# Splitting the attention output normalisation between the Scalar and Vector engines, with a new completion semaphore and a re-spaced schedule of score-segment turns

A Trainium2 kernel in raw Bass, reviewed for correctness before it was run.

## The reference

~~~python
import numpy as np
import jax
import jax.numpy as jnp
def _softmax(x, axis=-1):
    return jax.nn.softmax(x, axis=axis)
def _gelu(x):
    return jax.nn.gelu(x, approximate=True)
def _silu(x):
    return jax.nn.silu(x)
def _sigmoid(x):
    return jax.nn.sigmoid(x)
def _layernorm(x, axis=-1, eps=1e-05):
    m = jnp.mean(x, axis=axis, keepdims=True)
    v = jnp.var(x, axis=axis, keepdims=True)
    return (x - m) / jnp.sqrt(v + eps)
def _scatter_add(tgt, idx, src, axis=0):
    return tgt.at[idx].add(src)
def _segment_sum(src, seg, n):
    return jax.ops.segment_sum(src, seg, n)
kernel_name = 'mk_flamingo_gated_d1_seqx_r8_6fd95e'
def setup_inputs(seed: int=0):
    np.random.seed(seed)
    _w = jnp.asarray
    def _rec_inputs():
        import jax
        import jax.numpy as jnp
        _rk = jax.random.key(seed)
        x = -0.0003929 + 0.9999 * jax.random.normal(jax.random.fold_in(_rk, 1), (32, 56, 256), jnp.float32)
        _lenS = 56 - jax.random.randint(jax.random.fold_in(_rk, 7), (32,), 0, max(1, 56 // 4) + 1, jnp.int32)
        _lenS2 = 1500 - jax.random.randint(jax.random.fold_in(_rk, 8), (32,), 0, max(1, 1500 // 4) + 1, jnp.int32)
        _ctx_1024P = jax.random.normal(jax.random.fold_in(_rk, 11), (32, 16, 128), jnp.float32)
        _ctx_1024c = jax.random.dirichlet(jax.random.fold_in(_rk, 511), 0.3 * jnp.ones((16,), jnp.float32), (32, 1500))
        _ctx_1024t = jnp.einsum('bsk,bkd->bsd', _ctx_1024c, _ctx_1024P)
        _ctx_1024t = _ctx_1024t * jax.lax.rsqrt(jnp.mean(jnp.square(_ctx_1024t)) + 1e-12) * 0.953939
        ctx_1024 = -0.000494167 + 1.00018 * (_ctx_1024t + 0.3 * jax.random.normal(jax.random.fold_in(_rk, 611), (32, 1500, 128), jnp.float32))
        _validS = jnp.arange(56)[None, :] < _lenS[:, None]
        _validS2 = jnp.arange(1500)[None, :] < _lenS2[:, None]
        _causal = jnp.tril(jnp.ones((56, 56), dtype=bool))
        mask_BxS2_bf1 = jnp.ones((32, 1500), dtype=bool)
        _g = jax.random.normal(jax.random.fold_in(_rk, 9001), (2, 1), jnp.float32)
        _g = jnp.sign(_g) * jnp.maximum(jnp.abs(_g), 1.0) + (_g == 0) * 1.0
        g_xattn = _g[0]
        g_ffn = _g[1]
        return (x, ctx_1024, mask_BxS2_bf1, g_xattn, g_ffn)
    x, ctx_1024, mask_BxS2_bf1, g_xattn, g_ffn = _rec_inputs()
    def _L0_xattn_setup():
        import jax, jax.numpy as jnp
        import numpy as np
        N_HEADS = 16
        N_KV_HEADS = 8
        HEAD_DIM = 128
        D_TEXT = 256
        D_VISION = 128
        GROUPS = N_HEADS // N_KV_HEADS
        key = jax.random.key(seed)
        ks = jax.random.split(key, 6)
        B, T_text, T_vis = (4, 256, 72)
        text_hidden = jax.random.normal(ks[0], (B, T_text, D_TEXT), dtype=jnp.float32)
        vision_tokens = jax.random.normal(ks[1], (B, T_vis, D_VISION), dtype=jnp.float32)
        vision_mask = jnp.ones((B, T_vis), dtype=bool)
        s = 0.02
        Wq = jax.random.normal(ks[2], (D_TEXT, N_HEADS * HEAD_DIM), dtype=jnp.float32) * s
        Wk = jax.random.normal(ks[3], (D_VISION, N_KV_HEADS * HEAD_DIM), dtype=jnp.float32) * s
        Wv = jax.random.normal(ks[4], (D_VISION, N_KV_HEADS * HEAD_DIM), dtype=jnp.float32) * s
        Wo = jax.random.normal(ks[5], (N_HEADS * HEAD_DIM, D_TEXT), dtype=jnp.float32) * s
        return {'text_hidden': text_hidden, 'vision_tokens': vision_tokens, 'vision_mask': vision_mask, 'Wq': Wq, 'Wk': Wk, 'Wv': Wv, 'Wo': Wo}
    _L0_xattn_all = _L0_xattn_setup()
    _L0_xattn_in = {k: v for k, v in _L0_xattn_all.items() if k in ('Wq', 'Wk', 'Wv', 'Wo')}
    del _L0_xattn_all
    def _L0_ffn_setup():
        import jax, jax.numpy as jnp
        import numpy as np
        E = 8
        K = 2
        DIM = 256
        INTER = 176
        N_SHARED = 2
        STD = 0.02
        key = jax.random.key(seed)
        ks = jax.random.split(key, 9)
        B, S = (2, 256)
        return {'x': jax.random.normal(ks[0], (B, S, DIM), dtype=jnp.float32), 'gate_w': jax.random.normal(ks[1], (E, DIM), dtype=jnp.float32) * STD, 'router_bias': jnp.zeros((E,), dtype=jnp.float32), 'W1': jax.random.normal(ks[2], (E, DIM, INTER), dtype=jnp.float32) * STD, 'W3': jax.random.normal(ks[3], (E, DIM, INTER), dtype=jnp.float32) * STD, 'W2': jax.random.normal(ks[4], (E, INTER, DIM), dtype=jnp.float32) * STD, 'sw1': jax.random.normal(ks[5], (N_SHARED * INTER, DIM), dtype=jnp.float32) * STD, 'sw3': jax.random.normal(ks[6], (N_SHARED * INTER, DIM), dtype=jnp.float32) * STD, 'sw2': jax.random.normal(ks[7], (DIM, N_SHARED * INTER), dtype=jnp.float32) * STD}
    _L0_ffn_all = _L0_ffn_setup()
    _L0_ffn_in = {k: v for k, v in _L0_ffn_all.items() if k in ('gate_w', 'router_bias', 'W1', 'W3', 'W2', 'sw1', 'sw3', 'sw2')}
    del _L0_ffn_all
    return {'x': x, 'ctx_1024': ctx_1024, 'mask_BxS2_bf1': mask_BxS2_bf1, 'g_xattn': g_xattn, 'g_ffn': g_ffn, 'L0_xattn_Wq': _L0_xattn_in['Wq'], 'L0_xattn_Wk': _L0_xattn_in['Wk'], 'L0_xattn_Wv': _L0_xattn_in['Wv'], 'L0_xattn_Wo': _L0_xattn_in['Wo'], 'L0_ffn_gate_w': _L0_ffn_in['gate_w'], 'L0_ffn_router_bias': _L0_ffn_in['router_bias'], 'L0_ffn_W1': _L0_ffn_in['W1'], 'L0_ffn_W3': _L0_ffn_in['W3'], 'L0_ffn_W2': _L0_ffn_in['W2'], 'L0_ffn_sw1': _L0_ffn_in['sw1'], 'L0_ffn_sw3': _L0_ffn_in['sw3'], 'L0_ffn_sw2': _L0_ffn_in['sw2']}
def reference(x, ctx_1024, mask_BxS2_bf1, g_xattn, g_ffn, L0_xattn_Wq, L0_xattn_Wk, L0_xattn_Wv, L0_xattn_Wo, L0_ffn_gate_w, L0_ffn_router_bias, L0_ffn_W1, L0_ffn_W3, L0_ffn_W2, L0_ffn_sw1, L0_ffn_sw3, L0_ffn_sw2):
    import jax
    import jax.numpy as jnp
    def _L0_xattn_ref(text_hidden, vision_tokens, vision_mask, Wq, Wk, Wv, Wo):
        import jax, jax.numpy as jnp
        import numpy as np
        N_HEADS = 16
        N_KV_HEADS = 8
        HEAD_DIM = 128
        D_TEXT = 256
        D_VISION = 128
        GROUPS = N_HEADS // N_KV_HEADS
        B, T_text, _ = text_hidden.shape
        T_vis = vision_tokens.shape[1]
        scale = jnp.float32(np.sqrt(HEAD_DIM))
        q = (text_hidden @ Wq).reshape(B, T_text, N_HEADS, HEAD_DIM).transpose(0, 2, 1, 3)
        k = (vision_tokens @ Wk).reshape(B, T_vis, N_KV_HEADS, HEAD_DIM).transpose(0, 2, 1, 3)
        v = (vision_tokens @ Wv).reshape(B, T_vis, N_KV_HEADS, HEAD_DIM).transpose(0, 2, 1, 3)
        k = jnp.repeat(k, GROUPS, axis=1)
        v = jnp.repeat(v, GROUPS, axis=1)
        scores = jnp.einsum('bhtd,bhsd->bhts', q, k) / scale
        mask = vision_mask[:, None, None, :]
        scores = jnp.where(mask, scores, -jnp.inf)
        attn = jax.nn.softmax(scores, axis=-1)
        attn = jnp.nan_to_num(attn, nan=0.0)
        out = jnp.einsum('bhts,bhsd->bhtd', attn, v)
        out = out.transpose(0, 2, 1, 3).reshape(B, T_text, N_HEADS * HEAD_DIM)
        return out @ Wo
    def _L0_ffn_ref(x, gate_w, router_bias, W1, W3, W2, sw1, sw3, sw2):
        import jax, jax.numpy as jnp
        import numpy as np
        E = 8
        K = 2
        DIM = 256
        INTER = 176
        N_SHARED = 2
        STD = 0.02
        B, S, D = x.shape
        X = x.reshape(-1, D)
        T = X.shape[0]
        logits = jnp.einsum('td,ed->te', X, gate_w)
        scores = jax.nn.sigmoid(logits)
        sel = scores + router_bias[None, :]
        _, idx = jax.lax.top_k(sel, K)
        w = jnp.take_along_axis(scores, idx, axis=1)
        w = w / jnp.clip(jnp.sum(w, axis=-1, keepdims=True), 1e-12)
        gate_full = jnp.zeros((T, E), dtype=w.dtype).at[jnp.arange(T)[:, None], idx].set(w)
        h1 = jnp.einsum('td,edh->eth', X, W1)
        h3 = jnp.einsum('td,edh->eth', X, W3)
        y = jnp.einsum('eth,ehd->etd', jax.nn.silu(h1) * h3, W2)
        out = jnp.einsum('etd,te->td', y, gate_full)
        shared = jnp.einsum('th,dh->td', jax.nn.silu(jnp.einsum('td,hd->th', X, sw1)) * jnp.einsum('td,hd->th', X, sw3), sw2)
        out = out + shared
        return out.reshape(B, S, D)
    x = x + jnp.tanh(g_xattn[0]) * _L0_xattn_ref(_layernorm(x, axis=-1), ctx_1024, mask_BxS2_bf1, L0_xattn_Wq, L0_xattn_Wk, L0_xattn_Wv, L0_xattn_Wo)
    x = x + jnp.tanh(g_ffn[0]) * _L0_ffn_ref(_layernorm(x, axis=-1), L0_ffn_gate_w, L0_ffn_router_bias, L0_ffn_W1, L0_ffn_W3, L0_ffn_W2, L0_ffn_sw1, L0_ffn_sw3, L0_ffn_sw2)
    return x
_drawn_inputs = setup_inputs
def setup_inputs(seed=0):
    import zlib
    import numpy as np
    out = dict(_drawn_inputs(seed))
    spreads = {'L0_ffn_router_bias': (0.0, 0.8)}
    factors = {'L0_xattn_Wq': 8.0,
     'L0_xattn_Wk': 8.0,
     'L0_ffn_gate_w': 7.545,
     'L0_ffn_W1': 6.131,
     'L0_ffn_W3': 6.076,
     'L0_ffn_W2': 6.059,
     'L0_ffn_sw1': 3.061,
     'L0_ffn_sw3': 3.027,
     'L0_ffn_sw2': 3.028}
    for name, (base, spread) in spreads.items():
        noise = np.random.default_rng([zlib.crc32(name.encode()), seed]).standard_normal(out[name].shape)
        drawn = base * np.exp(spread * noise) if base else spread * noise
        out[name] = jnp.asarray(drawn.astype(out[name].dtype))
    for name, factor in factors.items():
        out[name] = (out[name] * factor).astype(out[name].dtype)
    return out
~~~

## The kernel before

This version passed the check below.

Parts that the change does not touch are left out, as marked.

~~~python
from contextlib import ExitStack
import concourse.bass as bass
from concourse import mybir
F32, F16, BF16, U8 = mybir.dt.float32, mybir.dt.float16, mybir.dt.bfloat16, mybir.dt.uint8
ACT = mybir.ActivationFunctionType
ALU = mybir.AluOpType
AX = mybir.AxisListType
B, T, D = 32, 56, 256
S, DV = 1500, 128
H, KV, DH = 16, 8, 128
E, TOPK, INTER, NSH = 8, 2, 176, 352
NC = 12
SP = S // NC
Q = H * T
NQ = Q // 128
HALF = Q // 2
NSEG, SEG = 3, S // 3
GB = 8
G = B // GB
GT = GB * T
NT, TT = 4, GT // 4
KD = D // 128
HID = E * INTER + NSH
NH = -(-HID // 128)
HLAST = HID - (NH - 1) * 128
VC = DV + 1
CUT = 512 - 3 * VC
EPS = 1e-5
MASKED = -1e30
WS = 64.0
NS = 256.0
LOW = 32
NPB = 4
LAG = 3
SEG_SLOTS = [(), (2, 3), (0, 2), (0, 2), (0, 2), (0, 2), (0, 2, 3), (0, 2), (0, 2), (0, 2, 3), (0,), ()]
OUT_SLOTS, MAX_SLOT, ROW_SLOTS = ((4, 1), (5, 1)), (11, 0), ((11, 2), (11, 3))
KEY_STEPS = {(0, 0): ("ct", 0), (0, 2): ("mask", 0), (1, 2): ("ct", 1), (2, 2): ("mask", 1), (3, 2): ("ct", 2),
             (4, 2): ("mask", 2), (6, 2): ("c", 0)}
POOL_CT, POOL_C = 4, 7
N_SEG = NQ * NSEG
N_M, N_O = N_SEG + 1 + len(ROW_SLOTS), len(OUT_SLOTS)
FIRST = [("seg", j) for j in range(N_SEG)] + [("max", 0), ("row", 0), ("row", 1)]
TURNS_AROUND = [(1, 0), (0, 1)] + [(1, 1)] * 11 + [(0, 0)] * (-(-(E * INTER + NSH) // 128) - 13)
assert sum(a + b for a, b in TURNS_AROUND) == N_M
def turn_plan(has_next, has_last):
    plan, n = [[[] for _ in range(4)] for _ in range(NC)], 0
    for k in range(NC):
        for slot in SEG_SLOTS[k] if has_next else ():
            plan[k][slot].append(("seg", n))
            n += 1
    assert n == (N_SEG if has_next else 0)
    if has_next:
        plan[MAX_SLOT[0]][MAX_SLOT[1]].append(("max", 0))
        for j, (k, slot) in enumerate(ROW_SLOTS):
            plan[k][slot].append(("row", j))
    if has_last:
# ... lines 57 to 59 left out
def build(nc, x, ctx, ctxT, mask, maskT, g_xattn, g_ffn, wqT, wkT, wvT, wo, gateT, rbias, w1, w3, w2, ident, pick,
          expand, before, low, out):
    with ExitStack() as stack:
        def sb(name, shape, dt):
            return stack.enter_context(nc.sbuf_tensor(name, shape, dt))
        def ps(name, shape, dt):
            return stack.enter_context(nc.psum_tensor(name, shape, dt))
        def sem(name):
            return stack.enter_context(nc.semaphore(name))
        sc_ps = [ps(f"sc_ps{i}", [128, 2, 512], F32) for i in range(2)]
        o_ps = ps("o_ps", [128, 2, 512], F32)
        a_ps = ps("a_ps", [128, 2, 512], F32)
        m_hl = [sb(f"m_{p}", [128, KD, H, 128], F16) for p in ("hi", "lo")]
# ... lines 73 to 89 left out
        q_st = sb("q_st", [128, 2, 2, Q], F16)
        c_f = sb("c_f", [128, NC, DV], F32)
        ct_f = sb("ct_f", [128, S], F32)
        mask_u8 = sb("mask_u8", [128, S], U8)
        keys = sb("keys", [128, 2, 2 * S + NC * (VC + DV)], F16)
        ct = [[keys[:, u, p * S:(p + 1) * S] for p in range(2)] for u in range(2)]
        cv = [keys[:, u, 2 * S:].rearrange("p (c n) -> p c n", c=NC) for u in range(2)]
# ... lines 97 to 110 left out
        den = sb("den", [128, NQ], F32)
        rden = sb("rden", [128, NQ], F32)
        o_f = sb("o_f", [128, NQ, DV], F32)
        xg = sb("xg", [128, NT, D], F32)
        xn = sb("xn", [128, NT, D], F32)
        max_junk = [xn[:, 2 * a:2 * a + 2, :].rearrange("p t d -> p (t d)")[:, 0:SEG] for a in range(2)]
        xt_f = o_f[:, :, :].rearrange("p j d -> p (j d)").rearrange("p (k n) -> p k n", k=KD)
        xt_hl = [sb(f"xt_{p}", [128, KD, GT], F16) for p in ("hi", "lo")]
        x_next = p_f[:, :, :].rearrange("p u n -> p (u n)")[:, 0:NT * D].rearrange("p (t n) -> p t n", t=NT)
# ... lines 120 to 149 left out
        mix_used = sem("mix_used")
        w_hi = sem("w_hi")
        w_ready = sem("w_ready")
        th_ready = sem("th_ready")
        gates_ready = sem("gates_ready")
        ctx_in = sem("ctx_in")
        staged = [sem(f"staged{u}") for u in range(2)]
        mask_ready = sem("mask_ready")
        ct_hi_ready = sem("ct_hi_ready")
        c_hi_ready = sem("c_hi_ready")
        split_done = sem("split_done")
        scored = sem("scored")
        shifted = sem("shifted")
        p_hi_ready = sem("p_hi_ready")
        p_f_ready = sem("p_f_ready")
        p_ready = sem("p_ready")
        summed = sem("summed")
        a_full = sem("a_full")
        a_used = sem("a_used")
        neg_ready = sem("neg_ready")
        o_ready = sem("o_ready")
        ot_hi = sem("ot_hi")
        dve_m = sem("dve_m")
        dve_o = sem("dve_o")
        x_next_in = sem("x_next_in")
        x_in = sem("x_in")
        ln_step = sem("ln_step")
        ln_sd = sem("ln_sd")
        ln_rstd = sem("ln_rstd")
        xn_ready = sem("xn_ready")
        xt_full = sem("xt_full")
        xt_hi_ready = sem("xt_hi_ready")
        xt_ready = sem("xt_ready")
        q_full = sem("q_full")
        q_hi_ready = sem("q_hi_ready")
        q_ready = sem("q_ready")
        proj_full = sem("proj_full")
        proj_copied = sem("proj_copied")
        proj_back = sem("proj_back")
        x2_ready = sem("x2_ready")
        logits_full = sem("logits_full")
        r_exp_ready = sem("r_exp_ready")
        r_step = sem("r_step")
# ... lines 193 to 207 left out
        wq_f = room1[:, 0:H * D].rearrange("p (h n) -> p h n", h=H)
        wk_f = room1[:, H * D:H * D + KV * DV].rearrange("p (h n) -> p h n", h=KV)
        wo_f = room2[:, 0:H * D].rearrange("p (h n) -> p h n", h=H)
        wv_f = room2[:, H * D:H * D + KV * DV].rearrange("p (h n) -> p h n", h=KV)
        w1_f = room3[:, 0:KD * HID].rearrange("p (k n) -> p k n", k=KD)
        w3_f = room4[:, 0:KD * HID].rearrange("p (k n) -> p k n", k=KD)
        w2_f = room2[:, 0:NH * D].rearrange("p (t n) -> p t n", t=NH)
        banks = [sc_ps[0][:, 0, :], sc_ps[0][:, 1, :], sc_ps[1][:, 0, :], sc_ps[1][:, 1, :]]
        ROOT_AT, TURN_X_AT, LOGITS_AT, ROUTER_AT = 2, 7, 11, 14
        W1_AT, W3_AT, W2_AT = 24, 4, 10
        a_banks = [a_ps[:, 0, :], a_ps[:, 1, :]]
        ffn_bank = [o_ps[:, 1, :]]
        N_CONSTS = 9
        N_ZERO = 6
        N_MIX = 2 * H
# ... lines 223 to 229 left out
        def turns_before(g, i):
            return g * ((N_M + N_O) * GB) + (i * (N_M + N_O) + (N_M if isinstance(i, int) and i == 0 else N_M - N_O))
        STEPS_M = 2
        def ln_of(g, has_next):
# ... lines 234 to 251 left out
        def _(sp):
# ... lines 253 to 270 left out
            sp.dma_start(w2_f[0:HLAST, NH - 1, :], w2[(NH - 1) * 128:HID, :]).then_inc(w2_in, 16)
            def batch(g, i, u, v, first, last):
                b = g * GB + i
                sp.wait_ge(split_done, b * 2 + 1)
# ... lines 275 to 281 left out
                sp.wait_ge(q_ready, g * H + H)
                if not first:
                    sp.wait_ge(scored, b * NC - NC + 1)
                sp.dma_start(q_st[:, u, :, :], q_all[:, bass.ds(i, 1), :, :].rearrange("p b u q -> p (b u) q")
# ... lines 286 to 290 left out
        def _(pool):
# ... lines 292 to 299 left out
            for u in range(2):
                last = nc.gpsimd.memset(cv[u][:, :, DV:VC], 1.0)
            last.then_inc(zeroed, 1)
            pool.wait_ge(zeroed, N_ZERO)
# ... lines 304 to 306 left out
            def split_c(b, u):
                pool.wait_ge(c_hi_ready, b + 1)
                nc.gpsimd.tensor_tensor(cv[u][0:SP, :, VC:], c_f[0:SP, :, :], cv[u][0:SP, :, 0:DV], ALU.subtract
                                        ).then_inc(split_done, 1)
            def batch(g, i, u, v, first, last):
                b = g * GB + i
                for k in range(NC):
                    pool.wait_ge(p_f_ready, b * NC + k + 1)
                    nc.gpsimd.tensor_tensor(p_hl[0:SP, k % NPB, 1, :], p_f[0:SP, k % 2, :], p_hl[0:SP, k % NPB, 0, :],
                                            ALU.subtract).then_inc(p_ready, 1)
                    if not last and k == POOL_CT:
                        split_ct(b + 1, 1 - u)
                    if not last and k == POOL_C:
                        split_c(b + 1, 1 - u)
            run = body_loop(pool, batch)
# ... lines 322 to 326 left out
        def _(act):
# ... lines 328 to 331 left out
            def split_x(n, keep_f, to=xt_hl):
                for k in range(KD):
                    act.wait_ge(xt_full, n * KD + k + 1)
                    if keep_f:
                        nc.scalar.activation(xt_f[:, k, :], o_ps[:, k, 0:GT], ACT.Copy)
                    nc.scalar.activation(to[0][:, k, :], o_ps[:, k, 0:GT], ACT.Copy).then_inc(xt_hi_ready, 1)
            def split_ct(b, u, first, s):
                if s == 0:
                    act.wait_ge(ctx_in, b * 64 + 64)
                    if not first:
                        act.wait_ge(scored, b * NC - NC + 1)
                at = slice(s * SEG, (s + 1) * SEG)
                nc.scalar.activation(ct[u][0][:, at], ct_f[:, at], ACT.Copy).then_inc(ct_hi_ready, 1)
            def split_c(b, u, first):
                if not first:
                    act.wait_ge(summed, b * NC - NC)
                nc.scalar.activation(cv[u][0:SP, :, 0:DV], c_f[0:SP, :, :], ACT.Copy).then_inc(c_hi_ready, 1)
            def masks(b, u, s):
                if s == 0:
                    act.wait_ge(neg_ready, b + 1)
                if s == NSEG - 1:
                    nc.scalar.activation(mask_c[0:SP, u, :], mask_n[0:SP, :], ACT.Copy, scale=-MASKED, bias=MASKED)
                at = slice(s * SEG, (s + 1) * SEG)
                nc.scalar.activation(mask_b[:, at], mask_u8[:, at], ACT.Copy, scale=-MASKED, bias=MASKED
                                     ).then_inc(mask_ready, 1)
            def out_turn(b, j, turn, a):
                lo, hi = (0, 512) if j == 0 else (512, Q)
                act.wait_ge(a_full, turn)
                nc.scalar.activation(q_all[:, bass.ds(b[1], 1), 0, lo:hi].rearrange("p b q -> p (b q)"),
                                     a_ps[:, a, 0:hi - lo], ACT.Copy).then_inc(ot_hi, 1)
            def batch(g, i, u, v, first, last):
                b = g * GB + i
                plan = turn_plan(not last, not first)
                turn, base = [0], turns_before(g, i)
                def fill(k, slots):
                    for kind, j in sum([plan[k][slot] for slot in slots], []):
                        turn[0] += 1
                        if kind == "out":
                            out_turn((b, i - 1), j, base + turn[0], (turn[0] - 1) % 2)
                def next_keys(k, step):
                    kind, s = KEY_STEPS.get((k, step), ("", 0)) if not last else ("", 0)
                    if kind == "ct":
                        split_ct(b + 1, 1 - u, first, s)
                    elif kind == "mask":
                        masks(b + 1, 1 - u, s)
                    elif kind == "c":
                        split_c(b + 1, 1 - u, first)
                for k in range(NC):
                    if first and k == 3:
                        act.wait_ge(stored, g * 16 + 16)
                        act.dma_start(xg[0:TT, :, :], x[bass.ds(g * GT, GT), :].rearrange("(t p) n -> p t n", p=TT)
                                      ).then_inc(x_in, 16)
                    n = b * NC + k
                    fill(k, (0, 1))
                    next_keys(k, 0)
                    act.wait_ge(shifted, n + 1)
                    if not (first and k < NPB):
                        act.wait_ge(summed, n - NPB + 1)
                    scores = sc_ps[k % 2][0:SP, :, 0:HALF]
                    nc.scalar.activation(p_hl[0:SP, k % NPB, 0, :].rearrange("p (a n) -> p a n", a=2), scores,
                                         ACT.Exp).then_inc(p_hi_ready, 1)
                    next_keys(k, 1)
                    if not (first and k < 2):
                        act.wait_ge(p_ready, n - 1)
                    nc.scalar.activation(p_f[0:SP, k % 2, :].rearrange("p (a n) -> p a n", a=2), scores,
                                         ACT.Exp).then_inc(p_f_ready, 1)
                    fill(k, (2, 3))
                    next_keys(k, 2)
            def load_next(g):
                act.dma_start(x_next[0:TT, :, :], x[bass.ds(g * GT, GT), :].rearrange("(t p) n -> p t n", p=TT)
                              ).then_inc(x_next_in, 16)
            def queries(g, heads=range(H)):
                for h in heads:
                    act.wait_ge(q_full, g * H + h + 1)
                    nc.scalar.activation(q_all[:, :, 0, h * T:(h + 1) * T],
                                         banks[h % 4][:, 0:GT].rearrange("p (b t) -> p b t", b=GB), ACT.Copy,
                                         scale=1 / WS).then_inc(q_hi_ready, 1)
            def first_keys(b0):
                for s in range(NSEG):
                    split_ct(b0, 0, True, s)
                    masks(b0, 0, s)
                split_c(b0, 0, True)
            run = body_loop(act, batch)
            def group(g, has_next):
                run(g)
                b_last, ln_next, ln_own = g * GB + GB - 1, *ln_of(g, has_next)
                for j in range(N_O):
                    out_turn((b_last, GB - 1), j, (g + 1) * ((N_M + N_O) * GB) - N_O + j + 1, j)
                if has_next:
                    load_next(g + 1)
                    root(ln_next)
                    first_keys(g * GB + GB)
                for k in range(KD):
                    act.wait_ge(proj_full, g * KD + k + 1)
                    nc.scalar.activation(proj_t[:, k, :], banks[k][:, 0:GT], ACT.Copy).then_inc(proj_copied, 1)
                    if k == 0 and has_next:
                        split_x(ln_next, False, xt_next_hl)
                if has_next:
                    queries(g + 1, range(0, ROOT_AT))
                root(ln_own)
                if has_next:
                    queries(g + 1, range(ROOT_AT, TURN_X_AT))
                split_x(ln_own, True)
                if has_next:
                    queries(g + 1, range(TURN_X_AT, ROUTER_AT))
                act.wait_ge(logits_full, g + 1)
                nc.scalar.activation(r_exp[0:TT, :, :].rearrange("p t e -> p (t e)"), a_ps[0:TT, 0, 0:NT * E], ACT.Exp,
                                     scale=-1.0).then_inc(r_exp_ready, 1)
                if has_next:
                    queries(g + 1, range(ROUTER_AT, H))
                for j in range(NH):
                    act.wait_ge(h_full, g * NH + j + 1)
                    if j >= 2:
                        act.wait_ge(h_step, (g * NH + j - 2) * 3 + 1)
                    nc.scalar.activation(s_f[:, j % 2, :], sc_ps[j % 2][:, 0, 0:GT], ACT.Silu, scale=1 / WS
                                         ).then_inc(silu_ready, 1)
                act.wait_ge(y_ready, g * NT + NT + 1)
                act.dma_start(out[bass.ds(g * GT, GT), :].rearrange("(t p) n -> p t n", p=TT), xg[0:TT, :, :]
                              ).then_inc(stored, 16)
            def high_of_w(w, w_f):
                nc.scalar.activation(w, w_f, ACT.Copy, scale=WS).then_inc(w_hi, 1)
            load_next(0)
            root(0)
            for n in range(N_MIX):
                if n == W1_AT:
                    act.wait_ge(w1_in, 16)
                    high_of_w(w1_hl[0][:, :, 0:HID], w1_f)
                (hi, _), scale = mix_out(n)
                act.wait_ge(mix_made, n + 1)
                nc.scalar.activation(hi, mix_ps(n), ACT.Copy, scale=scale).then_inc(mix_hi, 1)
            act.wait_ge(consts_in, 16 * N_CONSTS)
            nc.scalar.activation(gates_th[:, :], gates_in[:, :], ACT.Tanh).then_inc(th_ready, 1)
# ... lines 464 to 478 left out
        def _(dve):
# ... lines 480 to 490 left out
            def layer_norm(n, src, meanwhile=lambda: None):
# ... lines 492 to 505 left out
                for t in range(NT):
                    nc.vector.tensor_scalar(xn[0:TT, t, :], src[0:TT, t, :], mv[0:TT, t, 0:1], rstd[0:TT, t:t + 1],
                                            ALU.subtract, ALU.mult).then_inc(xn_ready, 1)
            def split_x(n, to=xt_hl):
                for k in range(KD):
                    dve.wait_ge(xt_hi_ready, n * KD + k + 1)
                    nc.vector.tensor_tensor(to[1][:, k, :], o_ps[:, k, 0:GT], to[0][:, k, :], ALU.subtract
                                            ).then_inc(xt_ready, 1)
            def queries(g, heads=range(H)):
                for h in heads:
                    dve.wait_ge(q_hi_ready, g * H + h + 1)
                    at = slice(h * T, (h + 1) * T)
                    nc.vector.scalar_tensor_tensor(q_all[:, :, 1, at],
                                                   banks[h % 4][:, 0:GT].rearrange("p (b t) -> p b t", b=GB), 1 / WS,
                                                   q_all[:, :, 0, at], ALU.mult, ALU.subtract).then_inc(q_ready, 1)
            def seg(b, n, turn, bank, a):
                s, j = n // NQ, n % NQ
# ... lines 523 to 537 left out
                s.then_inc(neg_ready, 1)
            def row(b, u, j, turn, bank):
                lo, hi = (0, 512) if j == 0 else (512, Q)
                dve.wait_ge(a_full, turn)
                nc.vector.tensor_copy(shift_b[:, u, lo:hi], bank[:, 0:hi - lo]).then_inc(a_used, 1)
            def shift(b, turn, bank):
                dve.wait_ge(a_full, turn)
                nc.vector.tensor_copy(max_hi[:, :], bank[0:64, 0:128]).then_inc(dve_m, 1)
                dve.wait_ge(dve_m, m_of(b) + 2)
                nc.vector.scalar_tensor_tensor(shift_m[0:64, :], max_hi[:, :], low_rows[:, 0:1], bank[0:64, 0:128],
                                               ALU.mult, ALU.add).then_inc(a_used, 1)
            def normalise(b):
                dve.wait_ge(summed, b * NC + NC)
                six = o_ps[:, 0:2, 0:3 * VC].rearrange("p a (j n) -> p a j n", j=3)
                one = [o_ps[:, 0, 3 * VC:], o_ps[:, 1, 3 * VC:3 * VC + VC - CUT]]
                nc.vector.tensor_scalar(den[:, 0:6].rearrange("p (a j) -> p a j", a=2), six[:, :, :, DV], 1e-30, None,
                                        ALU.max)
                nc.vector.tensor_scalar(den[:, 6:7], one[1][:, DV - CUT:VC - CUT], 1e-30, None, ALU.max).then_inc(dve_o, 1)
                dve.wait_ge(dve_o, b * 2 + 1)
                nc.vector.reciprocal(rden[:, :], den[:, :]).then_inc(dve_o, 1)
                dve.wait_ge(dve_o, b * 2 + 2)
                for a in range(2):
                    nc.vector.tensor_tensor(o_f[:, 3 * a:3 * a + 3, :], six[:, a, :, 0:DV],
                                            rden[:, 3 * a:3 * a + 3].unsqueeze(2).broadcast_to([128, 3, DV]), ALU.mult)
                nc.vector.tensor_scalar(o_f[:, 6, 0:CUT], one[0], rden[:, 6:7], None, ALU.mult)
                nc.vector.tensor_scalar(o_f[:, 6, CUT:DV], one[1][:, 0:DV - CUT], rden[:, 6:7], None, ALU.mult
                                        ).then_inc(o_ready, 1)
            def out_turn(b, i, j, a):
                lo, hi = (0, 512) if j == 0 else (512, Q)
                dve.wait_ge(ot_hi, b * N_O + j + 1)
                nc.vector.tensor_tensor(q_all[:, bass.ds(i, 1), 1, lo:hi].rearrange("p b q -> p (b q)"),
                                        a_ps[:, a, 0:hi - lo],
                                        q_all[:, bass.ds(i, 1), 0, lo:hi].rearrange("p b q -> p (b q)"),
                                        ALU.subtract).then_inc(a_used, 1)
            def add_shift(b, k, u, turns):
                dve.wait_ge(scored, b * NC + k + 2)
                if k == 0:
                    dve.wait_ge(a_used, turns)
                halves = sc_ps[k % 2][0:SP, :, 0:HALF]
                nc.vector.scalar_tensor_tensor(halves, halves, mask_c[0:SP, u, k:k + 1],
                                               shift_b[0:SP, u, :].rearrange("p (a n) -> p a n", a=2),
                                               ALU.add, ALU.add).then_inc(shifted, 1)
            def take(kind, j, g, i, u, base, n, places):
                b, turn, a, bank = g * GB + i, base + n, (n - 1) % 2, places[(n - 1) % len(places)]
                if kind == "seg":
# ... lines 583 to 589 left out
                elif kind == "out":
                    out_turn(b - 1, i - 1, j, a)
            def batch(g, i, u, v, first, last):
                b = g * GB + i
                plan = turn_plan(not last, not first)
                turn, base = 0, turns_before(g, i)
                for k in range(NC):
                    for slot in range(4):
                        if slot == 1:
                            if k == LAG - 1 and not first:
                                normalise(b - 1)
                            add_shift(b, k, u, base)
                        for kind, j in plan[k][slot]:
# ... lines 603 to 605 left out
            def group(g, has_next):
                run(g)
                b_last, ln_next, ln_own = g * GB + GB - 1, *ln_of(g, has_next)
                normalise(b_last)
                for j in range(N_O):
                    out_turn(b_last, GB - 1, j, j)
                if has_next:
                    dve.wait_ge(x_next_in, g * 16 + 32)
# ... lines 614 to 617 left out
                for t in range(NT):
                    nc.vector.scalar_tensor_tensor(xg[0:TT, t, :], banks[2 + t // 2][0:TT, (t % 2) * D:(t % 2 + 1) * D],
                                                   gates[0:TT, 0:1],
                                                   xg[0:TT, t, :], ALU.mult, ALU.add).then_inc(x2_ready, 1)
                dve.wait_ge(x2_ready, g * NT + NT)
                if has_next:
# ... lines 624 to 638 left out
                step(nc.vector.tensor_tensor(sel[0:TT, :, :], score[0:TT, :, :],
                                             bias_sb[0:TT, :].unsqueeze(1).broadcast_to([TT, NT, E]), ALU.add), 3)
                for t in range(NT):
                    other = sel[0:TT, t, :].unsqueeze(1).broadcast_to([TT, E, E])
                    own = sel[0:TT, t, :].unsqueeze(2).broadcast_to([TT, E, E])
                    nc.vector.tensor_tensor(ahead[0:TT, t, :, :], other, own, ALU.is_gt)
                    s = nc.vector.tensor_tensor(tied[0:TT, t, :, :], other, own, ALU.is_equal)
                step(s, 4)
                step(nc.vector.tensor_tensor(tied[0:TT, :, :, :].rearrange("p t e f -> p t (e f)"),
                                             tied[0:TT, :, :, :].rearrange("p t e f -> p t (e f)"),
                                             before_sb[0:TT, :].unsqueeze(1).broadcast_to([TT, NT, E * E]),
                                             ALU.mult), 5)
                step(nc.vector.tensor_tensor(ahead[0:TT, :, :, :], ahead[0:TT, :, :, :], tied[0:TT, :, :, :],
# ... lines 652 to 667 left out
                nc.vector.scalar_tensor_tensor(g_t[0:64, :], g_hi[:, :], low_rows[:, 0:1], a_ps[0:64, 0, 0:GT],
                                               ALU.mult, ALU.add).then_inc(g_ready, 1)
                next_turn0, taken = (g + 1) * ((N_M + N_O) * GB), [0]
                def turns(number):
# ... lines 672 to 674 left out
                for j in range(NH):
# ... lines 676 to 684 left out
                    nc.vector.scalar_tensor_tensor(v_f[:, 1, :], v_f[:, 0, :], 1 / WS, o_ps[:, 0, 0:GT],
                                                   ALU.mult, ALU.mult).then_inc(h_step, 1)
                    dve.wait_ge(h_step, n * 3 + 2)
                    nc.vector.tensor_copy(h_hl[:, j % 2, 0, 0:GT], v_f[:, 1, :]).then_inc(h_step, 1)
# ... lines 689 to 693 left out
                for t in range(NT):
                    acc = a_ps[0:TT, t // 2, (t % 2) * D:(t % 2 + 1) * D]
                    nc.vector.scalar_tensor_tensor(xg[0:TT, t, :], acc, gates[0:TT, 1:2], xg[0:TT, t, :],
                                                   ALU.mult, ALU.add).then_inc(y_ready, 1)
            def low_of_w(n, w, w_f, hi):
                dve.wait_ge(w_hi, n)
                nc.vector.scalar_tensor_tensor(w, w_f, WS, hi, ALU.mult, ALU.subtract).then_inc(w_ready, 1)
            dve.wait_ge(x_next_in, 16)
            layer_norm(0, x_next)
            for n in range(N_MIX):
                if n == W1_AT:
                    low_of_w(1, w1_hl[1][:, :, 0:HID], w1_f, w1_hl[0][:, :, 0:HID])
                (hi, lo), scale = mix_out(n)
                dve.wait_ge(mix_hi, n + 1)
                nc.vector.scalar_tensor_tensor(lo, mix_ps(n), scale, hi, ALU.mult, ALU.subtract
                                               ).then_inc(mix_used, 1)
            dve.wait_ge(mix_made, N_MIX)
            nc.vector.memset(w2_f[HLAST:128, NH - 1, :], 0.0).then_inc(zeroed_w2, 1)
            split_x(0)
            dve.wait_ge(th_ready, 1)
            nc.vector.tensor_scalar(gates[:, 0:1], gates_th[:, 0:1], 1 / NS, None, ALU.mult).then_inc(gates_ready, 1)
            nc.vector.tensor_scalar(gates[:, 1:2], gates_th[:, 1:2], 1 / WS, None, ALU.mult).then_inc(gates_ready, 1)
            queries(0, range(0, W3_AT))
            low_of_w(2, w3_hl[1][:, :, 0:HID], w3_f, w3_hl[0][:, :, 0:HID])
# ... lines 718 to 726 left out
        def _(pe):
            def product(outs, lhs, rhs, first=True, last=True, **kw):
                mm = None
                for n, (a, c) in enumerate(((0, 0), (0, 1), (1, 0))):
                    mm = nc.tensor.matmul(outs, lhs[a], rhs[c], start=first and n == 0, stop=last and n == 2, **kw)
                return mm
            pe.sem_inc(scored, 1)
# ... lines 734 to 748 left out
            def transpose_x(n):
                pe.wait_ge(xn_ready, n * NT + NT)
                for k in range(KD):
                    for t in range(NT):
                        mm = nc.tensor.transpose(o_ps[:, k, t * TT:(t + 1) * TT], xn[0:TT, t, k * 128:(k + 1) * 128],
                                                 id_sb[0:TT, 0:TT])
                    mm.then_inc(xt_full, 1)
# ... lines 756 to 763 left out
            def take(kind, j, g, i, u, v, base, n, places=a_banks, start=False):
                b, bank = g * GB + i, places[(n - 1) % len(places)]
                if kind == "row" and j == 0:
                    pe.wait_ge(a_used, base + (n - 1))
                elif not start or n > len(places):
                    pe.wait_ge(a_used, base + (n - len(places)))
                if kind == "seg":
                    s, t = j // NQ, j % NQ
                    if t == 0:
                        pe.wait_ge(ct_hi_ready, (b + 1) * NSEG + s + 1)
                    if j == 0:
                        pe.wait_ge(staged[1 - u], (v + u + 1) * 16)
                    mm = nc.tensor.matmul(bank[:, 0:SEG], q_st[:, 1 - u, 0, t * 128:(t + 1) * 128],
                                          ct[1 - u][0][:, s * SEG:(s + 1) * SEG], start=True, stop=True)
                elif kind == "row":
                    for t in (range(0, 4) if j == 0 else range(4, NQ)):
                        mm = nc.tensor.matmul(bank[:, (t % 4) * 128:(t % 4 + 1) * 128], pick_sb[:, t, :],
                                              shift_m[:, :], start=True, stop=True)
                elif kind == "max":
                    pe.wait_ge(neg_ready, b + 3)
                    mm = nc.tensor.transpose(bank[:, 0:128], neg_pad[:, :], id_sb[:, :])
                else:
                    if j == 0:
                        pe.wait_ge(o_ready, b)
                    for t in (range(0, 4) if j == 0 else range(4, NQ)):
                        mm = nc.tensor.transpose(bank[:, (t % 4) * 128:(t % 4 + 1) * 128], o_f[:, t, :], id_sb[:, :])
                mm.then_inc(a_full, 1)
            def scores(b, k, u, v, first, slot0):
                n = b * NC + k
                if not (first and k < 2):
                    pe.wait_ge(p_f_ready, n - 1)
                if k == 0:
                    pe.wait_ge(split_done, b * 2 + 2)
                keys_k = slice(k * SP, (k + 1) * SP)
                for n_pass, (kp, qp) in enumerate(((0, 0), (0, 1), (1, 0))):
                    for a in range(2):
                        mm = nc.tensor.matmul(sc_ps[k % 2][0:SP, a, 0:HALF], ct[u][kp][:, keys_k],
                                              q_st[:, u, qp, a * HALF:(a + 1) * HALF], start=n_pass == 0, stop=n_pass == 2)
                    if n_pass == 0:
                        slot0()
                mm.then_inc(scored, 1)
            def weighted(b, k, u, first, slot2):
                pe.wait_ge(p_ready, b * NC + k + 1)
                if k == 0:
                    pe.wait_ge(split_done, b * 2 + 3)
                    if not first:
                        pe.wait_ge(o_ready, b)
                hi, lo = p_hl[0:SP, k % NPB, 0, :], p_hl[0:SP, k % NPB, 1, :]
                for t in range(NQ):
                    q = slice(t * 128, (t + 1) * 128)
                    pieces = [(t // 3, (t % 3) * VC, 0, VC)] if t < 6 else [(0, 3 * VC, 0, CUT), (1, 3 * VC, CUT, VC)]
                    for n, (p, c, w) in enumerate(((hi, 0, VC), (hi, VC, DV), (lo, 0, VC))):
                        for bank, at, c0, c1 in pieces:
                            c1 = min(c1, w)
                            mm = nc.tensor.matmul(o_ps[:, bank, at:at + c1 - c0], p[:, q],
                                                  cv[u][0:SP, k, c + c0:c + c1],
                                                  start=k == 0 and t in (0, 3) and n == 0,
                                                  stop=k == NC - 1 and n == 2, skip_group_check=True)
                    if t == 3:
                        slot2()
                mm.then_inc(summed, 1)
            def batch(g, i, u, v, first, last):
                b = g * GB + i
                plan = turn_plan(not last, not first)
                base = turns_before(g, i)
                before = [0]
                def fill(k, slot):
                    for kind, j in plan[k][slot]:
                        before[0] += 1
                        take(kind, j, g, i, u, v, base, before[0])
                for k in range(NC):
                    if first and k == 1:
                        pe.wait_ge(y_ready, g * NT + 1)
                    if k == LAG - 1 and not first:
                        weighted(b - 1, NC - 1, 1 - u, False, lambda: None)
                    scores(b, k, u, v, first, lambda: fill(k, 0))
                    fill(k, 1)
                    if k >= LAG:
                        weighted(b, k - LAG, u, first, lambda: fill(k, 2))
                    elif k < LAG - 1 and not first:
                        weighted(b - 1, NC - LAG + k, 1 - u, False, lambda: fill(k, 2))
                    else:
                        fill(k, 2)
                    fill(k, 3)
            run = body_loop(pe, batch)
            def group(g, has_next):
                run(g)
                b_last, ln_next, ln_own = g * GB + GB - 1, *ln_of(g, has_next)
                next_turn0 = (g + 1) * ((N_M + N_O) * GB)
                for k in range(NC - LAG, NC):
                    weighted(b_last, k, 1, False, lambda: None)
                for j in range(N_O):
                    take("out", j, g, GB, 0, 0, next_turn0 - N_O, j + 1)
                pe.wait_ge(a_used, next_turn0)
                for k in range(KD):
# ... lines 859 to 862 left out
                    mm.then_inc(proj_full, 1)
                    if k == 0 and has_next:
                        transpose_x(ln_next)
                for k in range(KD):
# ... lines 867 to 943 left out
def kernel(x, ctx_1024, mask_BxS2_bf1, g_xattn, g_ffn, L0_xattn_Wq, L0_xattn_Wk, L0_xattn_Wv, L0_xattn_Wo,
# ... lines 945 to 987 left out
    aps = {n: nc.dram_tensor(f"in_{n}", a.shape, mb.dt.from_np(a.dtype), kind="ExternalInput").ap()
           for n, a in arrays.items()}
    out = nc.dram_tensor("out", (B * T, D), F32, kind="ExternalOutput").ap()
# ... lines 991 to 994 left out
~~~

## The change

The change shortens the Vector engine's work between two batches. The Scalar engine scales head tiles 0 to 2 of `o_ps` by `rden`, while the Vector engine keeps the denominators, the reciprocal and tiles 3 to 6. A new semaphore `o_act` tells the Tensor engine that the Scalar share is done, beside the existing `o_ready`. `SEG_SLOTS` is re-spaced so that fewer segment turns fall just after the normalisation, still 21 per batch.

~~~diff
--- before.py
+++ after.py
@@ -31,9 +31,9 @@
 NS = 256.0
 LOW = 32
 NPB = 4
 LAG = 3
-SEG_SLOTS = [(), (2, 3), (0, 2), (0, 2), (0, 2), (0, 2), (0, 2, 3), (0, 2), (0, 2), (0, 2, 3), (0,), ()]
+SEG_SLOTS = [(), (2, 3), (0, 2), (3,), (0, 3), (0, 2), (0, 2, 3), (0, 2), (0, 2, 3), (0, 2, 3), (0,), ()]
 OUT_SLOTS, MAX_SLOT, ROW_SLOTS = ((4, 1), (5, 1)), (11, 0), ((11, 2), (11, 3))
 KEY_STEPS = {(0, 0): ("ct", 0), (0, 2): ("mask", 0), (1, 2): ("ct", 1), (2, 2): ("mask", 1), (3, 2): ("ct", 2),
              (4, 2): ("mask", 2), (6, 2): ("c", 0)}
 POOL_CT, POOL_C = 4, 7
@@ -167,8 +167,9 @@
         a_full = sem("a_full")
         a_used = sem("a_used")
         neg_ready = sem("neg_ready")
         o_ready = sem("o_ready")
+        o_act = sem("o_act")
         ot_hi = sem("ot_hi")
         dve_m = sem("dve_m")
         dve_o = sem("dve_o")
         x_next_in = sem("x_next_in")
@@ -358,8 +359,14 @@
                 lo, hi = (0, 512) if j == 0 else (512, Q)
                 act.wait_ge(a_full, turn)
                 nc.scalar.activation(q_all[:, bass.ds(b[1], 1), 0, lo:hi].rearrange("p b q -> p (b q)"),
                                      a_ps[:, a, 0:hi - lo], ACT.Copy).then_inc(ot_hi, 1)
+            def normalise(b):
+                act.wait_ge(dve_o, b * 2 + 2)
+                for t in range(3):
+                    s = nc.scalar.activation(o_f[:, t, :], o_ps[:, 0, t * VC:t * VC + DV], ACT.Copy,
+                                             scale=rden[:, t:t + 1])
+                s.then_inc(o_act, 1)
             def batch(g, i, u, v, first, last):
                 b = g * GB + i
                 plan = turn_plan(not last, not first)
                 turn, base = [0], turns_before(g, i)
@@ -381,8 +388,10 @@
                         act.wait_ge(stored, g * 16 + 16)
                         act.dma_start(xg[0:TT, :, :], x[bass.ds(g * GT, GT), :].rearrange("(t p) n -> p t n", p=TT)
                                       ).then_inc(x_in, 16)
                     n = b * NC + k
+                    if k == LAG - 1 and not first:
+                        normalise(b - 1)
                     fill(k, (0, 1))
                     next_keys(k, 0)
                     act.wait_ge(shifted, n + 1)
                     if not (first and k < NPB):
@@ -414,8 +423,9 @@
             run = body_loop(act, batch)
             def group(g, has_next):
                 run(g)
                 b_last, ln_next, ln_own = g * GB + GB - 1, *ln_of(g, has_next)
+                normalise(b_last)
                 for j in range(N_O):
                     out_turn((b_last, GB - 1), j, (g + 1) * ((N_M + N_O) * GB) - N_O + j + 1, j)
                 if has_next:
                     load_next(g + 1)
@@ -555,11 +565,10 @@
                 nc.vector.tensor_scalar(den[:, 6:7], one[1][:, DV - CUT:VC - CUT], 1e-30, None, ALU.max).then_inc(dve_o, 1)
                 dve.wait_ge(dve_o, b * 2 + 1)
                 nc.vector.reciprocal(rden[:, :], den[:, :]).then_inc(dve_o, 1)
                 dve.wait_ge(dve_o, b * 2 + 2)
-                for a in range(2):
-                    nc.vector.tensor_tensor(o_f[:, 3 * a:3 * a + 3, :], six[:, a, :, 0:DV],
-                                            rden[:, 3 * a:3 * a + 3].unsqueeze(2).broadcast_to([128, 3, DV]), ALU.mult)
+                nc.vector.tensor_tensor(o_f[:, 3:6, :], six[:, 1, :, 0:DV],
+                                        rden[:, 3:6].unsqueeze(2).broadcast_to([128, 3, DV]), ALU.mult)
                 nc.vector.tensor_scalar(o_f[:, 6, 0:CUT], one[0], rden[:, 6:7], None, ALU.mult)
                 nc.vector.tensor_scalar(o_f[:, 6, CUT:DV], one[1][:, 0:DV - CUT], rden[:, 6:7], None, ALU.mult
                                         ).then_inc(o_ready, 1)
             def out_turn(b, i, j, a):
@@ -784,8 +793,9 @@
                     mm = nc.tensor.transpose(bank[:, 0:128], neg_pad[:, :], id_sb[:, :])
                 else:
                     if j == 0:
                         pe.wait_ge(o_ready, b)
+                        pe.wait_ge(o_act, b)
                     for t in (range(0, 4) if j == 0 else range(4, NQ)):
                         mm = nc.tensor.transpose(bank[:, (t % 4) * 128:(t % 4 + 1) * 128], o_f[:, t, :], id_sb[:, :])
                 mm.then_inc(a_full, 1)
             def scores(b, k, u, v, first, slot0):
@@ -807,8 +817,9 @@
                 if k == 0:
                     pe.wait_ge(split_done, b * 2 + 3)
                     if not first:
                         pe.wait_ge(o_ready, b)
+                        pe.wait_ge(o_act, b)
                 hi, lo = p_hl[0:SP, k % NPB, 0, :], p_hl[0:SP, k % NPB, 1, :]
                 for t in range(NQ):
                     q = slice(t * 128, (t + 1) * 128)
                     pieces = [(t // 3, (t % 3) * VC, 0, VC)] if t < 6 else [(0, 3 * VC, 0, CUT), (1, 3 * VC, CUT, VC)]
~~~

## The check

The check is the build for the chip, then a run in the instruction-level simulator with its race detector on. The run must end, and the outputs must be finite and agree with the reference within bounds. The ways it can end:

A. it passes
B. a data race: two accesses to the same memory (SBUF, PSUM or DRAM) that nothing orders, a PSUM bank conflict among them
C. a semaphore race: a wait that different increments can meet, or an increment or clear that is not ordered with a wait and can change what the wait sees
D. deadlock or hang: instructions wait on each other for ever, whether the build finds the cycle, the simulator stops, or the run times out
E. NaN or inf turns up in an output or on the way
F. wrong values: finite, but they differ from the reference by more than the check allows
G. a read of memory that was never written or still holds another tile's data, or an access out of bounds
H. the build refuses the kernel: no space, an operand or instruction that the hardware rules do not allow, or a check of the builder such as low-precision accumulation
I. the chip stops the program with an error

## The review, before the run

**PSUM `o_ps`, bank 0 (highest risk).** Head tiles 0–2 lie in bank 0 and tiles 3–5 in bank 1. Tile 6 straddles the two. `one[0] = o_ps[:, 0, 3 * VC:]` is bank 0, columns 387–511 (`CUT` = 125), and `one[1]` is in bank 1.

ACT now reads bank 0 three times through `o_ps[:, 0, t * VC:t * VC + DV]`. DVE still runs `nc.vector.tensor_scalar(o_f[:, 6, 0:CUT], one[0], rden[:, 6:7], None, ALU.mult)` on the same bank and all four quadrants.

Both engines start from the same event, `dve_o >= b * 2 + 2`. After that, DVE does not wait on `o_act` and ACT does not wait on `o_ready`. The two engines are joined only later, after both reads, so the reads are unordered.

They should also overlap in time:
- DVE first does 384 elements from bank 1, about (120+384)/0.96 ≈ 525 ns, then touches bank 0.
- ACT's three 128-element copies take at least (172+128)/1.2 = 250 ns each, so the third spans roughly 500–750 ns.

The bytes are disjoint and both accesses are reads, so this is not an ordinary data race. The Trainium skill's "PSUM — Partial Sum Buffer" page, however, says a ScalarE read against a VectorE read of one bank and quadrant collides, even at disjoint columns.

In the code shown, ACT and DVE reads of one bank are otherwise chained, for example by `xt_hi_ready`, `q_hi_ready`, `mix_hi`, `ot_hi` and `shifted`. This is the first visible pair that is not. Making DVE wait on `o_act` before `one[0]`, or giving that piece to ACT, would close it.

**`o_ps` against PE.** ACT inherits `summed` through DVE's wait and `dve_o`. The next overwrite, `weighted(b, 0)`, waits `o_ready >= b` and `o_act >= b`. At k = 2 PE runs no `weighted` for the new batch. At a group's end, `take("out")` waits on both before `transpose_x` writes `o_ps`. Safe.

**`rden`.** DVE rewrites it only after `summed` of the next batch. That follows PE's `o_act` wait, so ACT has finished reading. At a group's end DVE's `out_turn` waits `ot_hi`, which follows ACT's normalise. Safe.

**`o_f` and its alias `xt_f`.** ACT writes tiles 0–2 and DVE writes 3–6, so they are disjoint. PE transposes after both semaphores. Before the next write, ACT has waited on `a_full` for both out turns. For `xt_f`, ACT has waited on `logits_full`. Safe.

**Counts.** `o_act` rises once per normalise, so it is b after batch b-1, matching both PE waits. ACT calls `normalise` under the same conditions as DVE: `k == LAG - 1 and not first`, plus `b_last`. `dve_o` still rises twice per batch.

**Deadlock at k = 2.** ACT blocks until DVE's reciprocal. DVE first needs the (2, 0) segment and `summed`. PE supplies these from `weighted(b-1, 11)` and from `scores(b, 2)`, which needs `p_f_ready` only for k = 0. ACT has already issued that exponential. No cycle.

**Turn plan.** New segment counts for k = 1–10 are 2, 2, 1, 2, 2, 3, 2, 3, 3, 1 = 21 = `N_SEG`. Cumulative counts never run ahead of the old ones, so `ct_hi_ready` and the masks are ready no later relative to use. Out turns move from 8 and 11 to 7 and 10. All engines derive number and bank from the same plan, so parity agrees. The spacing seg, out, seg on one bank existed before.

**Operands and numerics.** `ACT.Copy` takes a [128, 1] fp32 scale, which ScalarE supports per partition. It reads fp32 PSUM and writes fp32 SBUF, the same product as before. The denominator clamp stays. No unwritten bytes are read.

**Least trusted place:** DVE's `one[0]` read beside ACT's `normalise`. The doubt is whether the detector counts two reads as a bank conflict. If it wants at least one write, the version passes.

Chances: A 0.43, B 0.49, C 0.01, D 0.02, E 0.01, F 0.01, G 0.01, H 0.015, I 0.005.

Forecast: B.

## The result

The version failed with a data race.

~~~text
PsumBankConflict: PSUM bank conflict (core 0): Activation READ(o_ps) and the earlier DVE READ(o_ps) both use PSUM bank 4, partitions 0-31, and nothing orders them: the earlier instruction is DVE instruction #251 and engine Activation is only synchronized with DVE instructions through #249. Two engines may not access one 2048-byte PSUM bank within the same 32-partition quadrant at the same time, reads included and whether or not their bytes overlap (here partitions 0-127 on DVE and 0-127 on Activation): the bank is one single-ported RAM per partition and the hardware does not arbitrate. On trn2 the NEFF runs to completion and NRT reports TRAINIUM_NC_ERROR_TYPE_PSUM_COLLISION (NRT_EXEC_COMPLETED_WITH_ERR, code 1004), a colliding read can return corrupted data and a colliding Activation or DVE write is mostly dropped; measured for every pairing of a PE write, an Activation read or write and a DVE read or write in one block, clean across quadrants and across banks. Order the two with a semaphore wait, or put them on different banks. (neuron-cc's scheduler fences such pairs, in a pass concourse does not run; Tile serializes the accesses to each PSUM bank.)
Prior Instruction I-2460 : DVE TensorScalarPtr out=[dt.float32@o_f_set+768:[[896, 128], [1, 125]]] in=[dt.float32@o_ps_set+387:[[1024, 128], [1, 125]], dt.float32@rden_set+6:[[7, 128], [1, 1]]] op0=AluOpType.mult reverse0=False op1=AluOpType.bypass reverse1=False apply_transpose=False is_tensor_scalar_addr=False is_scalar_tensor_tensor=False is_tensor_tensor_scan=False negate_second_output=False 
Current Instruction I-784 : ACT Activation wait:S[dve_o]>=R[Activation_tmp_781] out=[dt.float32@o_f_set:[[896, 128], [1, 128]]] in=[dt.float32@o_ps_set:[[1024, 128], [1, 128]], 0, dt.float32@rden_set:[[7, 128], [1, 1]], 0] func=ActivationFunctionType.Copy 
~~~

## The repair

A later version passed the same check. Against the failing version:

~~~diff
--- before.py
+++ after.py
@@ -357,20 +357,21 @@
                                      ).then_inc(mask_ready, 1)
             def out_turn(b, j, turn, a):
                 lo, hi = (0, 512) if j == 0 else (512, Q)
                 act.wait_ge(a_full, turn)
                 nc.scalar.activation(q_all[:, bass.ds(b[1], 1), 0, lo:hi].rearrange("p b q -> p (b q)"),
                                      a_ps[:, a, 0:hi - lo], ACT.Copy).then_inc(ot_hi, 1)
             def normalise(b):
                 act.wait_ge(dve_o, b * 2 + 2)
                 for t in range(3):
-                    s = nc.scalar.activation(o_f[:, t, :], o_ps[:, 0, t * VC:t * VC + DV], ACT.Copy,
+                    nc.scalar.activation(o_f[:, t, :], o_ps[:, 0, t * VC:t * VC + DV], ACT.Copy,
                                              scale=rden[:, t:t + 1])
+                s = nc.scalar.activation(o_f[:, 6, 0:CUT], o_ps[:, 0, 3 * VC:], ACT.Copy, scale=rden[:, 6:7])
                 s.then_inc(o_act, 1)
             def batch(g, i, u, v, first, last):
                 b = g * GB + i
                 plan = turn_plan(not last, not first)
                 turn, base = [0], turns_before(g, i)
                 def fill(k, slots):
                     for kind, j in sum([plan[k][slot] for slot in slots], []):
                         turn[0] += 1
                         if kind == "out":
@@ -553,29 +554,28 @@
             def shift(b, turn, bank):
                 dve.wait_ge(a_full, turn)
                 nc.vector.tensor_copy(max_hi[:, :], bank[0:64, 0:128]).then_inc(dve_m, 1)
                 dve.wait_ge(dve_m, m_of(b) + 2)
                 nc.vector.scalar_tensor_tensor(shift_m[0:64, :], max_hi[:, :], low_rows[:, 0:1], bank[0:64, 0:128],
                                                ALU.mult, ALU.add).then_inc(a_used, 1)
             def normalise(b):
                 dve.wait_ge(summed, b * NC + NC)
                 six = o_ps[:, 0:2, 0:3 * VC].rearrange("p a (j n) -> p a j n", j=3)
-                one = [o_ps[:, 0, 3 * VC:], o_ps[:, 1, 3 * VC:3 * VC + VC - CUT]]
+                seventh = o_ps[:, 1, 3 * VC:3 * VC + VC - CUT]
                 nc.vector.tensor_scalar(den[:, 0:6].rearrange("p (a j) -> p a j", a=2), six[:, :, :, DV], 1e-30, None,
                                         ALU.max)
-                nc.vector.tensor_scalar(den[:, 6:7], one[1][:, DV - CUT:VC - CUT], 1e-30, None, ALU.max).then_inc(dve_o, 1)
+                nc.vector.tensor_scalar(den[:, 6:7], seventh[:, DV - CUT:VC - CUT], 1e-30, None, ALU.max).then_inc(dve_o, 1)
                 dve.wait_ge(dve_o, b * 2 + 1)
                 nc.vector.reciprocal(rden[:, :], den[:, :]).then_inc(dve_o, 1)
                 dve.wait_ge(dve_o, b * 2 + 2)
                 nc.vector.tensor_tensor(o_f[:, 3:6, :], six[:, 1, :, 0:DV],
                                         rden[:, 3:6].unsqueeze(2).broadcast_to([128, 3, DV]), ALU.mult)
-                nc.vector.tensor_scalar(o_f[:, 6, 0:CUT], one[0], rden[:, 6:7], None, ALU.mult)
-                nc.vector.tensor_scalar(o_f[:, 6, CUT:DV], one[1][:, 0:DV - CUT], rden[:, 6:7], None, ALU.mult
+                nc.vector.tensor_scalar(o_f[:, 6, CUT:DV], seventh[:, 0:DV - CUT], rden[:, 6:7], None, ALU.mult
                                         ).then_inc(o_ready, 1)
             def out_turn(b, i, j, a):
                 lo, hi = (0, 512) if j == 0 else (512, Q)
                 dve.wait_ge(ot_hi, b * N_O + j + 1)
                 nc.vector.tensor_tensor(q_all[:, bass.ds(i, 1), 1, lo:hi].rearrange("p b q -> p (b q)"),
                                         a_ps[:, a, 0:hi - lo],
                                         q_all[:, bass.ds(i, 1), 0, lo:hi].rearrange("p b q -> p (b q)"),
                                         ALU.subtract).then_inc(a_used, 1)
             def add_shift(b, k, u, turns):
~~~

## Which parts matter

Each of these was run through the same check:

- only the part of the repair at lines 366 to 368 (from `s = nc.scalar.activation(o_f[:, t, :], o_ps[:, 0, t * VC:t * VC + DV],`) of the failing version: failed with a data race, as before
- the repair without its part at lines 366 to 368 (from `s = nc.scalar.activation(o_f[:, t, :], o_ps[:, 0, t * VC:t * VC + DV],`) of the failing version: produced NaN or inf ("NonfiniteError: a_ps has 16000 nan elements, 32.55208333333333%")

## Why

The fault is a pair of PSUM reads of one bank that nothing orders. `o_ps` is `[128, 2, 512]` fp32, so `o_ps[:, 0, :]` fills one 2 KiB bank. Two `sc_ps` tensors of two banks each are declared before it, which fits the tool's "bank 4".

Two places in the changed code read that bank after the reciprocal:
- On ACT: `s = nc.scalar.activation(o_f[:, t, :], o_ps[:, 0, t * VC:t * VC + DV], ACT.Copy,` for t = 0, 1, 2.
- On DVE, unchanged: `nc.vector.tensor_scalar(o_f[:, 6, 0:CUT], one[0], rden[:, 6:7], None, ALU.mult)`, where `one[0]` is `o_ps[:, 0, 3 * VC:]`.

The tool's operands match. The DVE read starts at 3·129 = 387 with 125 elements and writes `o_f` at 6·128 = 768. The ACT read starts at `o_ps` 0, uses `rden` 0 and writes `o_f` 0, so it is the t = 0 copy.

ACT's only link to DVE here is `act.wait_ge(dve_o, b * 2 + 2)`, which the reciprocal satisfies. After the reciprocal DVE issues the product for tiles 3 to 5 and then the `one[0]` product. That fits the message: ACT is synchronized through #249 (the reciprocal), and the conflicting instruction is #251, two later. DVE does not wait for ACT, and ACT does not wait for `o_ready`. PE joins them later, through `o_ready` and `o_act`, which comes after both reads. Before the change DVE did all these reads itself, so no such pair existed.

The repair divides the work by bank. ACT gains `s = nc.scalar.activation(o_f[:, 6, 0:CUT], o_ps[:, 0, 3 * VC:], ACT.Copy, scale=rden[:, 6:7])`, and `o_act` now counts this last copy. DVE loses its `one[0]` product. In `normalise`, after the reciprocal, ACT reads only bank 0 of `o_ps` and DVE only its bank 1. DVE's earlier denominator read of bank 0 is ordered before ACT by `dve_o`. This is a cure: the pair no longer exists.

The part runs give each half its job:
- With only the ACT lines the run fails with a data race, as before. Its message is not printed: DVE's `one[0]` read still stands unordered beside ACT's reads, and both engines now also write `o_f[:, 6, 0:CUT]` with nothing between them. Taking out DVE's `one[0]` product removes both pairs.
- With only the rest, `o_f[:, 6, 0:CUT]` has no writer in either `normalise`. PE transposes tile 6 into `a_ps`, and 125 feature rows × 128 columns gives the reported 16000 NaNs. The second out turn spans 896 − 512 = 384 columns, and 16000 / (128 × 384) = 32.552 %, the printed percentage. So the ACT lines only take over the work that DVE gives up.

Replacing the list `one` with `seventh` and dropping `s =` inside the loop follow from this and decide nothing themselves. The new `SEG_SLOTS`, the `o_act` semaphore and PE's two waits on it stand unchanged in the version that passed, so they are not the fault.

The wait value is held in a register, so the message does not say which batch it was. A DVE wait on `o_act` before `one[0]` should also order the pair, but that was not run.

## On a chip

It can do harm on a chip. The Trainium skill's page "PSUM — Partial Sum Buffer" reports that a ScalarE read overlapping a VectorE read in one bank and quadrant raises `PSUM_COLLISION` (status 1004) even at disjoint columns, mostly with wrong data for the readers. No run on a chip is shown, so whether these two reads overlap in time there rests only on the code leaving them unordered.

## The review in hindsight

The review was right and named the exact pair. The deciding step was to follow both engines from their common start: "Both engines start from the same event, `dve_o >= b * 2 + 2`. After that, DVE does not wait on `o_act` and ACT does not wait on `o_ready`." It had first noticed that tile 6 straddles the banks, so a split by head tile is not a split by bank. One of its two suggested fixes, "giving that piece to ACT", is the repair that passed.

Two points are weaker. It left A at 0.43 over "whether the detector counts two reads as a bank conflict", although the PSUM page it cited includes reads against reads on the chip; that page does not speak of the detector, so the doubt itself was open.

Its timing sketch put the collision at the third ACT copy against a DVE read still to come. The tool reported ACT's first copy, with the DVE read as the earlier one; its complaint is that nothing orders the two, so it neither confirms nor refutes the times. The missing order was the dependable argument; the nanoseconds were not needed.

## What to carry to other kernels

When work on a PSUM tensor is divided between ScalarE and VectorE, divide it by bank (or quadrant), not by logical tile, and look for a tile that straddles two banks. Reads by these two engines of disjoint columns in one bank and quadrant still need a semaphore between them, and a shared start event or a join on a third engine does not order them. When a piece moves from one engine to the other, change both sides together: the part runs here gave a data race again with one half and NaN from unwritten data with the other.
